# A change to a kernel

A Trainium2 kernel in raw Bass. Each change is traced through the code before it is run; then its result is given, and at the end why.

## The inputs

The reference program's inputs, by name, type and shape:

~~~text
x: float32 [1, 2048, 256]
ctx_1024: float32 [1, 1601, 256]
_lenS2: int32 [1]
L0_xattn_ln_g: float32 [256]
L0_xattn_ln_b: float32 [256]
L0_xattn_Wq: float32 [256, 1024]
L0_xattn_bq: float32 [1024]
L0_xattn_Wk: float32 [256, 1024]
L0_xattn_bk: float32 [1024]
L0_xattn_Wv: float32 [256, 1024]
L0_xattn_bv: float32 [1024]
L0_xattn_Wo: float32 [1024, 256]
L0_xattn_bo: float32 [256]
L0_ffn_gate_w: float32 [8, 256]
L0_ffn_w1: float32 [8, 512, 256]
L0_ffn_w2: float32 [8, 256, 512]
L0_ffn_w3: float32 [8, 512, 256]
~~~

## The kernel

This version passes the check below. Parts that the changes do not touch are left out, as marked.

~~~python
from contextlib import ExitStack
import concourse.bass as bass
from concourse import mybir
P = 128
F32 = mybir.dt.float32
BF16 = mybir.dt.bfloat16
I32 = mybir.dt.int32
U32 = mybir.dt.uint32
ALU = mybir.AluOpType
ACT = mybir.ActivationFunctionType
AX_X = mybir.AxisListType.X
S, D, H, HD = 2048, 256, 16, 64
L = 1601
E, FF = 8, 512
EPS = 1e-5
DT = D // P
KT = -(-L // P)
LP = KT * P
ST = S // P
PAIRS = H // 2
QC = 512
CH = S // QC
QT = QC // P
VW = 2 * HD + 1
BLOCKS = 2 * CH
LAG = 2
PRING = 4
QK_UNITS = 8
# ... lines 29 to 32 left out
class Plan:
    def __init__(self, kt):
        self.kt = kt
        self.gsize = [2] * (kt // 2) + [1] * (kt % 2)
        self.groups = len(self.gsize)
        self.pool_groups = (1, self.groups // 2 + 1)
        self.dve_groups = tuple(m for m in range(self.groups) if m not in self.pool_groups)
# ... lines 40 to 70 stand in the diff
    def row_block(self, s):
        i, m = divmod(s, self.groups)
        return i + 1 if m == self.groups - 2 else None
    def hook_slot(self, k):
        return self.groups * (1 + k // 2) + (0, 2)[k % 2]
    def v_tiles(self, v):
        return range(4 * v, min(4 * v + 4, self.kt))
    def unit_block(self, u):
        kind, c = divmod(u, 4)
# ... lines 80 to 92 left out
def need(eng, sem, index, per, count, least=0):
    if isinstance(index, int):
        if per * index + count > 0:
            eng.wait_ge(sem, per * index + count)
    else:
        assert per * least + count > 0
        eng.wait_ge(sem, index * per + count)
def hi_half(ap):
    return ap.bitcast(BF16)
def build(nc, x, ctx_in, length, g, b, w_pairs, b_pairs, bv_cols, wo, bo, gate, w_exp, rope, keypos, consts, out):
    o_dram = nc.dram_tensor("attention_out", [S, H * HD], F32, kind="Internal").ap()
    x_slots = nc.dram_tensor("expert_inputs", [MT * P, 2 * D], BF16, kind="Internal").ap()
    y_slots = nc.dram_tensor("expert_outputs", [MT * P, D], F32, kind="Internal").ap()
    with ExitStack() as whole:
        def sem(name):
            return whole.enter_context(nc.semaphore(name))
        def maker(stack):
            def sb(name, shape, dt=F32):
                return stack.enter_context(nc.sbuf_tensor(name, shape, dt))
            def pb(name, shape, dt=F32):
                return stack.enter_context(nc.psum_tensor(name, shape, dt))
            return sb, pb
        sb, _ = maker(whole)
# ... lines 116 to 118 left out
        ident_b = sb("ident_b", [P, P], BF16)
# ... lines 120 to 125 left out
        with ExitStack() as upto_attend:
            sb, _ = maker(upto_attend)
            XH = sb("XH", [P, DT, S], BF16)
            XL = sb("XL", [P, DT, S], BF16)
            CHI = sb("CHI", [P, DT, LP], BF16)
            CLO = sb("CLO", [P, DT, LP], BF16)
# ... lines 132 to 138 left out
            bqk = sb("bqk", [P, 2])
# ... lines 140 to 143 left out
def prepare(nc, sem, maker, have):
# ... lines 145 to 149 left out
    w32, w_hi, w_lo, bqk, w_loaded, w_hi_made, w_lo_made = (have[k] for k in (
        "w32", "w_hi", "w_lo", "bqk", "w_loaded", "w_hi_made", "w_lo_made"))
    XH, XL, CHI, CLO, ropeq, ropek, invalid, validc, ident_b, eps_col, ident = (have[k] for k in (
        "XH", "XL", "CHI", "CLO", "ropeq", "ropek", "invalid", "validc", "ident_b", "eps_col", "ident"))
    NT = KT + ST
    with ExitStack() as ctx:
        sb, pb = maker(ctx)
# ... lines 157 to 164 left out
        groups = [(r, t, min(t + GN, z)) for r, (a, z) in enumerate(rounds) for t in range(a, z, GN)]
# ... lines 166 to 204 left out
        turns = [(CHI, CLO, d, t, min(4, KT - t), 0) for t in range(0, KT, 4) for d in range(DT)]
        turns += [(XH, XL, d, t, min(4, ST - t), KT) for t in range(0, ST, 4) for d in range(DT)]
        C_TURNS = sum(at == 0 for *_, at in turns)
        with nc.Block() as block:
# ... lines 209 to 228 left out
            def _(act):
# ... lines 230 to 254 left out
                for n, (r, t, z) in enumerate(groups[:C_GROUPS]):
                    for j in range(t, z):
                        ins = act.activation(Z[:, j, :], Z[:, j, :], ACT.Identity, scale=rstd[:, n, j - t:j - t + 1],
                                             bias=shift[:, n, j - t:j - t + 1])
# ... lines 259 to 275 left out
            def _(dve):
# ... lines 277 to 305 left out
                def mask(n):
                    hi, lo, d, t, k, at = turns[n]
# ... lines 308 to 310 left out
                def low(n):
                    hi, lo, d, t, k, at = turns[n]
                    dve.wait_ge(hi_made, n + 1)
                    dve.tensor_tensor(lo[:, d, t * P:(t + k) * P], T32[:, n % NS, 0:k * P],
                                      hi[:, d, t * P:(t + k) * P], ALU.subtract).then_inc(lo_made, 1)
# ... lines 316 to 343 left out
            def _(pool):
# ... lines 345 to 353 left out
                pool.tensor_tensor(w_lo[:], w32[:], w_hi[:], ALU.subtract).then_inc(w_lo_made, 1)
# ... lines 355 to 382 left out
def attend(nc, sem, maker, have):
    XH, XL, CHI, CLO, ropeq, ropek, invalid, validc, ident_b = (have[k] for k in (
        "XH", "XL", "CHI", "CLO", "ropeq", "ropek", "invalid", "validc", "ident_b"))
    w_pairs, b_pairs, o_dram = (have[k] for k in ("w_pairs", "b_pairs", "o_dram"))
    w32, w_hi, w_lo, bqk, w_loaded, w_hi_made, w_lo_made = (have[k] for k in (
        "w32", "w_hi", "w_lo", "bqk", "w_loaded", "w_hi_made", "w_lo_made"))
    length = have["length"].unsqueeze(0)
    with ExitStack() as ctx:
        sb, pb = maker(ctx)
        Q1 = [sb(f"Q1_{a}", [P, S], BF16) for a in range(2)]
# ... lines 393 to 401 stand in the diff
        by_cos = sb("by_cos", [P, QC])
        by_sin = sb("by_sin", [P, QC])
        turned_raw = sb("turned_raw", [P, QC])
        turned = sb("turned", [P, 2, QC])
# ... lines 406 to 412 stand in the diff
        o_sum = sb("o_sum", [P, QT, HD])
# ... lines 414 to 437 stand in the diff
        rden_made = sem("rden_made")
        o_summed = sem("o_summed")
        o_made = sem("o_made")
# ... lines 441 to 446 stand in the diff
            program(PAIRS - 1, True)
        with nc.Block() as block:
            @block.tensor
            def _(pe):
                def program(pl):
                    def project(pair, u, least=0):
# ... lines 453 to 463 stand in the diff
                            steps = [(w, z, d) for d in range(DT) for w, z in ((w_hi, hi), (w_hi, lo), (w_lo, hi))]
                            for j, (w, z, d) in enumerate(steps):
                                ins = pe.matmul(pj[:, 0:n], w[:, kind, d, :], z[:, d, cols], start=j == 0, stop=j == len(steps) - 1)
                        else:
                            for k, t in enumerate(pl.v_tiles(u - QK_UNITS)):
                                steps = [(z, w, d) for d in range(DT) for z, w in ((CHI, w_hi), (CHI, w_lo), (CLO, w_hi))]
# ... lines 470 to 477 stand in the diff
                        if m == 0:
# ... lines 479 to 503 stand in the diff
                        a, _ = set_of(i)
                        if s in (0, pl.groups * CH):
# ... lines 506 to 512 left out
                        for j, (n, t) in enumerate(pl.tiles_of(s)):
                            hi = hi_half(prob[:, s % PRING, j, :])
                            for qt in range(QT):
                                at = (qt % 2) * VW
                                pe.matmul(pv[:, qt // 2, at:at + VW], hi[:, 2 * qt * P + 1:2 * (qt + 1) * P:2], VV[a][:, t, :],
                                          start=t == 0 and qt % 2 == 0, stop=False, skip_group_check=True)
# ... lines 519 to 555 stand in the diff
                for_key_count(pe, length, program)
            @block.scalar
            def _(act):
                def program(pl):
# ... lines 560 to 595 stand in the diff
                        if 0 <= k - QK_UNITS < pl.v_units:
# ... lines 597 to 607 stand in the diff
                        act.activation(o_raw[:, i % 2, :, :].rearrange("p (b t) v -> p b t v", b=2),
                                       pv[:, :, 0:2 * VW].rearrange("p b (t v) -> p b t v", t=2), ACT.Copy).then_inc(o_copied, 1)
# ... lines 610 to 636 stand in the diff
                            evacuate(0, k)
                        if 0 <= k - QK_UNITS < pl.v_units:
# ... lines 639 to 645 stand in the diff
                for_key_count(act, length, program)
            @block.vector
            def _(dve):
# ... lines 649 to 655 stand in the diff
                        kind, cols, n = pl.unit_block(u)
                        need(dve, cos_done, pair, QK_UNITS, u + 1, least)
                        need(dve, sin_done, pair, QK_UNITS, u + 1, least)
                        need(dve, qk_lo_made, pair, QK_UNITS, u - 1, least)
                        if kind == 0:
                            dve.tensor_tensor(turned[:, u % 2, 0:n], by_cos[:, 0:n], by_sin[:, 0:n], ALU.add).then_inc(turn_done, 1)
                            return
                        dve.tensor_tensor(turned_raw[:, 0:n], by_cos[:, 0:n], by_sin[:, 0:n], ALU.add).then_inc(raw_done, 1)
                        need(dve, raw_done, pair, 4, u - 4 + 1, least)
                        if u == 4:
                            dve.tensor_copy(key0[:], turned_raw[:, 0:1]).then_inc(key0_made, 1)
                            need(dve, key0_made, pair, 1, 1, least)
                        dve.scalar_tensor_tensor(out=turned[:, u % 2, 0:n], in0=invalid[:, cols], scalar=key0[:, 0:1],
# ... lines 669 to 694 stand in the diff
                        need(dve, o_copied, p, BLOCKS, i + 1 + 1)
# ... lines 696 to 722 stand in the diff
                    for k in range(pl.units + 2):
                        if 0 <= k - QK_UNITS < pl.v_units:
                            v_lo(0, k - QK_UNITS)
                        if 0 <= k - 2 < QK_UNITS:
# ... lines 727 to 737 stand in the diff
                for_key_count(dve, length, program)
            @block.gpsimd
            def _(pool):
                def program(pl):
                    def split_weights(pair, least=0):
                        need(pool, w_hi_made, pair, 1, 1, least)
                        pool.tensor_tensor(w_lo[:], w32[:], w_hi[:], ALU.subtract).then_inc(w_lo_made, 1)
                    def sines(pair, u, least=0):
                        kind, cols, n = pl.unit_block(u)
                        need(pool, swapped[u % 4], pair, 64 * 2, 64 * (u // 4 + 1), least)
                        need(pool, turn_done, pair, QK_UNITS, u, least)
                        pool.tensor_tensor(by_sin[:, 0:n], q32s[:, u % 4, 0:n], (ropeq, ropek)[kind][:, 1, cols], ALU.mult).then_inc(sin_done, 1)
                    def qk_lo(pair, u, least=0):
                        kind, cols, n = pl.unit_block(u)
# ... lines 752 to 765 stand in the diff
                        need(pool, rden_made, p, BLOCKS, i + 1)
                        pool.tensor_tensor(o_sum[:], o_raw[:, i % 2, :, 0:HD], o_raw[:, i % 2, :, HD:2 * HD], ALU.add).then_inc(o_summed, 1)
                        need(pool, o_summed, p, BLOCKS, i + 1)
                        need(pool, o_stored[i % 2], p, 16 * BLOCKS // 2, 16 * (i // 2 + 1))
                        pool.tensor_tensor(o_out[:, i % 2, :, :], o_sum[:], rden[:, i % 2, :].unsqueeze(2).to_broadcast([P, QT, HD]),
                                           ALU.mult).then_inc(o_made, 1)
# ... lines 772 to 778 stand in the diff
                        for s in range(LAG, BLOCKS * pl.groups + LAG):
                            slot(p, s, last)
                            if not last:
                                if s == pl.groups - 1:
                                    split_weights(p + 1, 1)
                                for k in range(pl.units + 2):
                                    if s == pl.hook_slot(k):
                                        hooks(p + 1, k, 1)
                    pool.sem_inc(o_made, 2)
                    for k in range(QK_UNITS + 3):
                        if 0 <= k - 1 < QK_UNITS:
# ... lines 790 to 795 stand in the diff
                for_key_count(pool, length, program)
            @block.sync
            def _(sp):
# ... lines 799 to 805 stand in the diff
                                sp.dma_start(q32s[a:a + 32, u % 4, 0:n], q32[z:z + 32, u % 4, 0:n]).then_inc(swapped[u % 4], 16)
                    def load_q(pair, a):
                        need(sp, qk_lo_made, pair, QK_UNITS, 4, 0 if isinstance(pair, int) else 1)
                        r = slice(a * HD, (a + 1) * HD)
                        sp.dma_start(Q1[a][0:HD, :], next_hi[0][r, :]).then_inc(q_loaded[a], 16)
# ... lines 811 to 822 stand in the diff
                    def store(p, i):
# ... lines 824 to 826 left out
                        sp.dma_start(rows[:, :, bass.ds(p * P + a * HD, HD)], o_out[:, i % 2, :, :]).then_inc(o_stored[i % 2], 16)
# ... lines 828 to 846 left out
                    for i in range(2):
                        sp.sem_inc(o_stored[i], 16)
# ... lines 849 to 859 left out
def experts(nc, sem, maker, have):
    x, gate, w_exp, o_dram, out, wo_hi, wo_lo, bob = (have[k] for k in (
        "x", "gate", "w_exp", "o_dram", "out", "wo_hi", "wo_lo", "bob"))
    ident, ident_b, eps_col, rank8, cst, x_slots, y_slots, zeroed = (have[k] for k in (
        "ident", "ident_b", "eps_col", "rank8", "cst", "x_slots", "y_slots", "zeroed"))
    with ExitStack() as both:
        sb, _ = maker(both)
# ... lines 867 to 873 left out
def project_out(nc, sem, maker, have):
# ... lines 875 to 880 left out
    with ExitStack() as ctx:
        sb, pb = maker(ctx)
# ... lines 883 to 911 left out
        with nc.Block() as block:
# ... lines 913 to 919 left out
            def _(act):
# ... lines 921 to 926 left out
                for step in range(STEPS):
                    t = step
                    if t < ST:
# ... lines 930 to 932 left out
                        act.activation(OH[:, t % 2, :, :], ot[t % 2][:].rearrange("p b k c -> p (b k) c"), ACT.Copy).then_inc(oh_made, 1)
                    t = step - 2
                    if 0 <= t < ST:
                        act.wait_ge(mv_made, t + 1)
                        act.activation(std[:, t % 2:t % 2 + 1], mv[:, t % 2, 1:2], ACT.Sqrt, bias=eps_col[:]).then_inc(sd_made, 1)
                    t = step - 4
                    if 0 <= t < ST:
# ... lines 940 to 942 left out
                        act.activation(YF[:, t % 2, :, :], yt[:, 0:DT, :], ACT.Copy).then_inc(yf_made, 1)
# ... lines 944 to 1036 left out
    cst, rank8, ident_b, x_slots, y_slots, zeroed = (have[k] for k in ("cst", "rank8", "ident_b", "x_slots", "y_slots", "zeroed"))
    at = P + KT + E
# ... lines 1039 to 1046 left out
        sb, pb = maker(ctx)
# ... lines 1048 to 1060 left out
        slot = sb("slot", [P, 2, ST], U32)
# ... lines 1062 to 1085 left out
        py = [pb(f"py{i}", [P, 512]) for i in range(2)]
# ... lines 1087 to 1124 left out
                def turn(q, tiles_, last):
                    for j in tiles_:
                        if not last or j + 2 < tiles_.stop:
                            load(j + 2, q)
                        store(j - 1, q)
# ... lines 1130 to 1156 left out
                def turn(q, tiles_, last):
                    for j in tiles_:
                        silu(j, q)
                        results(j - 1, q)
# ... lines 1161 to 1272 left out
                def low(i, q=0):
                    need(dve, hid_made, q, TURN, i + 1 + 1)
                    dve.tensor_tensor(hid_lo[:, i % 2, :], hid[:, i % 2, :], hi_half(hid[:, i % 2, :])[:, 1::2],
                                      ALU.subtract).then_inc(hid_lo_made, 1)
# ... lines 1277 to 1280 left out
                def turn(q, tiles_, last):
                    for j in tiles_:
                        turn_low(j - 1, q)
                        hidden(j, q)
                        if not last or j + 1 < tiles_.stop:
                            turn_x(j + 1, q)
                        low(j, q)
# ... lines 1288 to 1351 left out
                def turn(q, tiles_, last):
                    def owner_of(j):
                        return pe.value_load(owner[0:1, bass.ds(q * TURN + j, 1)], min_val=0, max_val=E - 1)
                    before, mine = owner_of(0), owner_of(1)
                    for j in tiles_:
                        up(mine, 0, j, q)
                        turn_hidden(j - 1, q)
                        up(mine, 1, j, q)
                        if not last or j + 1 < tiles_.stop:
                            turn_x(j + 1, q)
                        down(before, j - 1, q)
                        if j + 1 < tiles_.stop:
                            before, mine = mine, owner_of(j + 1)
# ... lines 1365 to 1389 left out
    order = np.concatenate([np.arange(0, HD, 2), np.arange(1, HD, 2)])
    cols = (np.arange(H)[:, None] * HD + order[None, :]).reshape(-1)
# ... lines 1392 to 1406 left out
    key = np.arange(LP, dtype=np.float32)
# ... lines 1408 to 1425 left out
~~~

## The check

Each version is built for the chip and then run in the instruction-level simulator with its race detector on. The run must end, and the outputs must be finite and agree with the reference within bounds. A version can fail by a data race, a semaphore race, a deadlock, NaN or inf, wrong values, a read of memory that it has not written, or a refusal by the build. The simulator fills memory that was never written with NaN and refuses most reads of bytes that still belong to an earlier tile.

## Change 1, to the kernel above

~~~diff
--- before.py
+++ after.py
@@ -40,31 +40,37 @@
         self.kc = kt * P // 4
         self.v_units = -(-kt // 4)
         self.units = QK_UNITS + self.v_units
-        if kt * P <= 3 * 512:
-            self.width = -(-kt * P // 3)
-            self.parts = [[min(j * self.width, kt * P - self.width)] for j in range(3)]
-            self.part_slots = 3
-        else:
-            self.width = -(-L // 4)
-            self.parts = [[2 * h * self.width, (2 * h + 1) * self.width] for h in range(2)]
-            self.part_slots = 1
-        self.block_parts = QT * len(self.parts)
-        order = [m % self.groups for m in range(-2, self.groups - 2)]
-        each = [self.block_parts // self.groups] * self.groups
-        for j in sorted(range(self.groups), key=lambda j: order[j] not in self.pool_groups)[:self.block_parts % self.groups]:
-            each[j] += 1
-        self.parts_at = [list(range(sum(each[:j]), sum(each[:j + 1]))) for j in range(self.groups)]
+        self.pad = self.units % 2
+        self.lead = self.units + self.pad
+        self.turns = BLOCKS * kt + self.lead
+        self.first_part = self.groups - 6
+        self.places = [self.placed(last) for last in (False, True)]
+    def placed(self, last):
+        place, at = {}, self.lead
+        for s in range(BLOCKS * self.groups + LAG):
+            for n, t in self.tiles_of(s):
+                place["tile", n] = at
+                at += 1
+            for u in range(self.units):
+                if s == self.hook_slot(u) and not last:
+                    place["unit", u] = at
+                    at += 1 + self.pad * (u == self.units - 1)
+        return place
+    def tile_place(self, n, last):
+        return self.places[last]["tile", n]
+    def unit_place(self, u):
+        return self.places[False]["unit", u]
+    def v_before(self, place):
+        for v in range(self.v_units):
+            if self.unit_place(QK_UNITS + v) == place - 2:
+                return v
+        return None
     def tiles_of(self, s):
         i, m = divmod(s, self.groups)
         return [(self.kt * i + 2 * m + j, 2 * m + j) for j in range(self.gsize[m])]
     def parts_of(self, s):
         i, m = divmod(s, self.groups)
-        ahead, at = (2, m - self.groups + 2) if m >= self.groups - 2 else (1, m + 2)
-        return [(i + ahead, n // len(self.parts), n % len(self.parts)) for n in self.parts_at[at]]
-    def part_banks(self, qt, h):
-        n = len(self.parts[h])
-        first = (len(self.parts) * qt + h) % self.part_slots * n
-        return range(first, first + n)
+        return [(i + 1 + (self.first_part + qt < 0), qt) for qt in range(QT) if (self.first_part + qt) % self.groups == m]
     def column_block(self, s):
         i, m = divmod(s, self.groups)
         return i + 1 if m == self.groups - 3 else None
@@ -393,9 +399,11 @@
         Q2 = [sb(f"Q2_{a}", [HD + 1, S], BF16) for a in range(2)]
         K1 = [sb(f"K1_{a}", [P, LP], BF16) for a in range(2)]
         K2 = [sb(f"K2_{a}", [HD + 1, LP], BF16) for a in range(2)]
+        KD = [sb(f"KD_{a}", [P, LP // 2], BF16) for a in range(2)]
         VV = [sb(f"VV_{a}", [P, KT, VW], BF16) for a in range(2)]
         next_hi = [sb("next_q_hi", [P, S], BF16), sb("next_k_hi", [P, LP], BF16)]
         next_lo = [sb("next_q_lo", [P, S], BF16), sb("next_k_lo", [P, LP], BF16)]
+        next_kd = sb("next_kd", [P, LP // 2], BF16)
         next_v = sb("next_v", [P, 2, KT, VW], BF16)
         q32 = sb("q32", [P, 4, QC])
         q32s = sb("q32s", [P, 4, QC])
@@ -406,7 +414,8 @@
         key0 = sb("key0", [P, 1])
         prob = sb("prob", [P, PRING, 2, QC])
         prob_lo = sb("prob_lo", [P, PRING, 2, QC], BF16)
-        part_max = sb("part_max", [P, 2, QT, 3])
+        above = sb("above", [P, 2, 2, LP // 4])
+        part_max = sb("part_max", [P, 2, QT])
         max_col = sb("max_col", [P, QT], BF16)
         o_raw = sb("o_raw", [P, 2, QT, VW])
         rden = sb("rden", [P, 2, QT])
@@ -414,24 +423,24 @@
         o_out = sb("o_out", [P, 2, QT, HD])
         sc = [pb(f"sc{i}", [P, QC]) for i in range(2)]
         pv = pb("pv", [P, 2, 512])
-        mx = pb("mx", [P, 3, 512])
-        pj = pb("pj", [P, 512])
-        pj_ready = sem("pj_ready")
-        pj_read_act = sem("pj_read_act")
+        mx_first = pb("mx_first", [P, 2, 512])
+        mx_diff = pb("mx_diff", [P, 2, 512])
+        unit_ready = sem("unit_ready")
+        sc_read = sem("sc_read")
         swapped = [sem(f"swapped{i}") for i in range(4)]
         cos_done, sin_done, raw_done, turn_done = sem("cos_done"), sem("sin_done"), sem("raw_done"), sem("turn_done")
         key0_made = sem("key0_made")
-        qk_hi_made, qk_lo_made = sem("qk_hi_made"), sem("qk_lo_made")
-        v_hi_made, v_lo_made = sem("v_hi_made"), sem("v_lo_made")
+        qk_hi_made, qk_lo_made, kd_made = sem("qk_hi_made"), sem("qk_lo_made"), sem("kd_made")
+        v_lo_made = sem("v_lo_made")
         q_loaded = [sem("q_loaded0"), sem("q_loaded1")]
         k_loaded = [sem("k_loaded0"), sem("k_loaded1")]
         v_loaded = [sem("v_loaded0"), sem("v_loaded1")]
         ones_made = sem("ones_made")
         scores_ready = sem("scores_ready")
-        exp_done = sem("exp_done")
         lo_dve, lo_pool = sem("lo_dve"), sem("lo_pool")
         pv_done = sem("pv_done")
         part_ready = sem("part_ready")
+        above_made, above_seen = sem("above_made"), sem("above_seen")
         part_read = sem("part_read")
         col_made, row_ready, row_made = sem("col_made"), sem("row_ready"), sem("row_made")
         o_copied = sem("o_copied")
@@ -441,6 +450,11 @@
         o_stored = [sem("o_stored0"), sem("o_stored1")]
         def set_of(block_):
             return block_ // CH % 2, block_ % CH
+        def unit_read(eng, pl, pair, u, least=0):
+            if isinstance(pair, int):
+                eng.wait_ge(sc_read, u + 1)
+            else:
+                need(eng, sc_read, pair, pl.turns, pl.unit_place(u) + 1 - pl.turns, least)
         def body(program, loop_engine):
             with loop_engine.Fori(0, PAIRS - 1) as p:
                 program(p, False)
@@ -453,11 +467,19 @@
                         if u == 0:
                             need(pe, w_hi_made, pair, 1, 1, least)
                             need(pe, w_lo_made, pair, 1, 1, least)
-                            need(pe, v_lo_made, pair, pl.v_units, 0, least)
-                        elif u <= QK_UNITS:
-                            need(pe, pj_read_act, pair, QK_UNITS, u, least)
+                        if isinstance(pair, int):
+                            place = u
+                            if u >= 2:
+                                pe.wait_ge(sc_read, u - 1)
+                            if u >= QK_UNITS + 2:
+                                pe.wait_ge(v_lo_made, u - QK_UNITS - 1)
                         else:
-                            need(pe, v_lo_made, pair, pl.v_units, u - QK_UNITS, least)
+                            place = pl.unit_place(u)
+                            need(pe, sc_read, pair, pl.turns, place - 1 - pl.turns, least)
+                            v = pl.v_before(place)
+                            if v is not None:
+                                need(pe, v_lo_made, pair, pl.v_units, v + 1, least)
+                        pj = sc[place % 2]
                         if u < QK_UNITS:
                             kind, cols, n = pl.unit_block(u)
                             hi, lo = ((XH, XL), (CHI, CLO))[kind]
@@ -470,8 +492,8 @@
                                 for j, (z, w, d) in enumerate(steps):
                                     ins = pe.matmul(pj[:, k * P:(k + 1) * P], z[:, d, t * P:(t + 1) * P], w[:, 2, d, :],
                                                     start=j == 0, stop=j == len(steps) - 1)
-                        ins.then_inc(pj_ready, 1)
-                    def scores(p, s):
+                        ins.then_inc(unit_ready, 1)
+                    def scores(p, s, last):
                         i, m = divmod(s, pl.groups)
                         a, c = set_of(i)
                         q = slice(c * QC, (c + 1) * QC)
@@ -479,25 +501,36 @@
                             need(pe, row_made, p, BLOCKS, i + 1)
                         for n, t in pl.tiles_of(s):
                             k = slice(t * P, (t + 1) * P)
-                            need(pe, exp_done, p, BLOCKS * pl.kt, n + 1)
-                            pe.matmul(sc[n % 2][:], K1[a][:, k], Q1[a][:, q], start=True, stop=False)
-                            pe.matmul(sc[n % 2][:], K2[a][:, k], Q2[a][:, q], start=False, stop=True).then_inc(scores_ready, 1)
-                    def part(p, b_, qt, h):
+                            place = pl.tile_place(n, last)
+                            need(pe, sc_read, p, pl.turns, place - 1)
+                            v = None if last else pl.v_before(place)
+                            if v is not None:
+                                need(pe, v_lo_made, p, pl.v_units, pl.v_units + v + 1)
+                            if s < LAG and n < 2:
+                                need(pe, v_lo_made, p, pl.v_units, pl.v_units)
+                            pe.matmul(sc[place % 2][:], K1[a][:, k], Q1[a][:, q], start=True, stop=False)
+                            pe.matmul(sc[place % 2][:], K2[a][:, k], Q2[a][:, q], start=False, stop=True).then_inc(scores_ready, 1)
+                    def part(p, b_, qt):
                         a, c = set_of(b_)
-                        if c == 0 and qt == 0 and h == 0:
+                        n = QT * b_ + qt
+                        if c == 0 and qt == 0:
                             need(pe, q_loaded[a], p, 48, 48 * (1 + b_ // BLOCKS))
-                            need(pe, k_loaded[a], p, 48, 48 * (1 + b_ // BLOCKS))
-                        if qt == 0 and h == 0:
+                            need(pe, k_loaded[a], p, 64, 64 * (1 + b_ // BLOCKS))
+                        if qt == 0:
                             need(pe, row_made, p, BLOCKS, b_)
-                        need(pe, part_read, p, BLOCKS * pl.block_parts, pl.block_parts * b_ + len(pl.parts) * qt + h + 1)
-                        for bank, k0 in zip(pl.part_banks(qt, h), pl.parts[h]):
-                            ins = pe.matmul(mx[:, bank, 0:pl.width], Q1[a][:, c * QC + qt * P:c * QC + (qt + 1) * P],
-                                            K1[a][:, k0:k0 + pl.width], start=True, stop=True)
+                        need(pe, above_made, p, BLOCKS * QT, n)
+                        need(pe, part_read, p, BLOCKS * QT, n)
+                        cols = slice(c * QC + qt * P, c * QC + (qt + 1) * P)
+                        for h in range(2):
+                            keys = slice(h * pl.kc, (h + 1) * pl.kc)
+                            pe.matmul(mx_diff[:, h, 0:pl.kc], Q1[a][HD:P, cols], KD[a][HD:P, keys], start=True, stop=True)
+                            ins = pe.matmul(mx_first[:, h, 0:pl.kc], Q1[a][0:HD, cols], K1[a][0:HD, keys], start=True, stop=True)
                         ins.then_inc(part_ready, 1)
                     def max_row(p, b_):
+                        need(pe, above_made, p, BLOCKS * QT, QT * (b_ + 1))
                         need(pe, col_made, p, BLOCKS, b_ + 1)
                         for qt in range(QT):
-                            ins = pe.matmul(mx[0:1, 0, qt * P:(qt + 1) * P], max_col[:, qt:qt + 1], ident_b[:], start=True, stop=True)
+                            ins = pe.matmul(mx_diff[0:1, 0, qt * P:(qt + 1) * P], max_col[:, qt:qt + 1], ident_b[:], start=True, stop=True)
                         ins.then_inc(row_ready, 1)
                     def times_v(p, s):
                         i, m = divmod(s, pl.groups)
@@ -519,37 +552,31 @@
                                 ins = pe.matmul(pv[:, qt // 2, at + HD:at + VW], prob_lo[:, s % PRING, j, qt * P:(qt + 1) * P],
                                                 VV[a][:, t, HD:VW], start=False, stop=t == pl.kt - 1, skip_group_check=True)
                         ins.then_inc(pv_done, 1)
-                    def slot_scores(p, s, last):
+                    def slot(p, s, last):
                         if not (last and s >= BLOCKS * pl.groups):
-                            scores(p, s)
-                    def slot(p, s, last):
+                            scores(p, s, last)
+                        if s >= LAG:
+                            times_v(p, s - LAG)
+                        for u in range(pl.units):
+                            if not last and s == pl.hook_slot(u):
+                                project(p + 1, u, 1)
+                        for b_, qt in pl.parts_of(s):
+                            if not (last and b_ >= BLOCKS):
+                                part(p, b_, qt)
                         if pl.row_block(s) is not None and not (last and pl.row_block(s) >= BLOCKS):
                             max_row(p, pl.row_block(s))
-                        behind = pl.row_block(s) is not None
-                        if behind:
-                            slot_scores(p, s, last)
-                        for n, (b_, qt, h) in enumerate(pl.parts_of(s)):
-                            if not (last and b_ >= BLOCKS):
-                                part(p, b_, qt, h)
-                            if n == 0 and not behind:
-                                slot_scores(p, s, last)
-                        if s >= LAG:
-                            times_v(p, s - LAG)
                     def pair(p, last):
                         for s in range(LAG, BLOCKS * pl.groups + LAG):
                             slot(p, s, last)
-                            for u in range(pl.units):
-                                if not last and s == pl.hook_slot(u):
-                                    project(p + 1, u, 1)
                     pe.sem_inc(pv_done, PRING)
                     for u in range(pl.units):
                         project(0, u)
                     pe.wait_ge(ones_made, 2)
-                    for n in range(pl.block_parts):
-                        part(0, 0, n // len(pl.parts), n % len(pl.parts))
+                    for qt in range(QT):
+                        part(0, 0, qt)
                     max_row(0, 0)
-                    for b_, qt, h in pl.parts_of(-2) + pl.parts_of(-1):
-                        part(0, b_, qt, h)
+                    for b_, qt in pl.parts_of(-1):
+                        part(0, b_, qt)
                     for s in range(LAG):
                         slot(0, s, False)
                     body(pair, pe)
@@ -560,36 +587,39 @@
                     def load_weights(pair, least=0):
                         need(act, w_lo_made, pair, 1, 0, least)
                         act.dma_start(w32[:], w_pairs[bass.ds(pair, 1)].rearrange("a p k c n -> p (a k) c n")).then_inc(w_loaded, 16)
-                        need(act, pj_read_act, pair, QK_UNITS, 0, least)
+                        need(act, sc_read, pair, pl.turns, pl.lead - pl.turns, least)
                         act.dma_start(bqk[:], b_pairs[bass.ds(pair, 1)].rearrange("a p k -> p (a k)")).then_inc(w_loaded, 16)
                     def split_weights(pair, least=0):
                         need(act, w_loaded, pair, 32, 32, least)
-                        need(act, pj_ready, pair, pl.units, 0, least)
+                        need(act, unit_ready, pair, pl.units, 0, least)
                         act.activation(w_hi[:], w32[:], ACT.Copy).then_inc(w_hi_made, 1)
+                    def unit_bank(pair, u):
+                        return sc[(u if isinstance(pair, int) else pl.unit_place(u)) % 2]
                     def evacuate(pair, u, least=0):
                         kind, cols, n = pl.unit_block(u)
-                        need(act, pj_ready, pair, pl.units, u + 1, least)
+                        need(act, unit_ready, pair, pl.units, u + 1, least)
                         need(act, swapped[u % 4], pair, 64 * 2, 64 * (u // 4), least)
                         need(act, turn_done, pair, QK_UNITS, u - 3, least)
-                        act.activation(q32[:, u % 4, 0:n], pj[:, 0:n], ACT.Identity,
-                                       bias=bqk[:, kind:kind + 1]).then_inc(pj_read_act, 1)
+                        act.activation(q32[:, u % 4, 0:n], unit_bank(pair, u)[:, 0:n], ACT.Identity,
+                                       bias=bqk[:, kind:kind + 1]).then_inc(sc_read, 1)
                     def qk_hi(pair, u, least=0):
                         kind, cols, n = pl.unit_block(u)
                         need(act, turn_done, pair, QK_UNITS, u + 1, least)
                         if u in (0, 4):
                             for a in range(2):
-                                need(act, (q_loaded, k_loaded)[kind][a], pair, 48, 0, least)
+                                need(act, (q_loaded, k_loaded)[kind][a], pair, (48, 64)[kind], 0, least)
                         act.activation(next_hi[kind][:, cols], turned[:, u % 2, 0:n], ACT.Copy).then_inc(qk_hi_made, 1)
                     def v_hi(pair, v, least=0):
                         ts = pl.v_tiles(v)
-                        need(act, pj_ready, pair, pl.units, QK_UNITS + v + 1, least)
+                        pj = unit_bank(pair, QK_UNITS + v)
+                        need(act, unit_ready, pair, pl.units, QK_UNITS + v + 1, least)
                         if v == 0:
                             for a in range(2):
                                 need(act, v_loaded[a], pair, 16, 0, least)
-                        for a in range(2):
-                            ins = act.activation(next_v[:, a, ts[0]:ts[-1] + 1, HD:2 * HD],
-                                                 pj[:, 0:len(ts) * P].rearrange("p (t c) -> p t c", c=P)[:, :, a * HD:(a + 1) * HD], ACT.Copy)
-                        ins.then_inc(v_hi_made, 1)
+                        hi = [act.activation(next_v[:, a, ts[0]:ts[-1] + 1, HD:2 * HD],
+                                             pj[:, 0:len(ts) * P].rearrange("p (t c) -> p t c", c=P)[:, :, a * HD:(a + 1) * HD], ACT.Copy)
+                              for a in range(2)]
+                        hi[1].then_inc(sc_read, 2 if v == pl.v_units - 1 and pl.pad else 1)
                     def hooks(pair, k, least=0):
                         if 0 <= k - 2 < QK_UNITS:
                             qk_hi(pair, k - 2, least)
@@ -597,11 +627,17 @@
                             v_hi(pair, k - QK_UNITS, least)
                         if k < QK_UNITS:
                             evacuate(pair, k, least)
-                    def exps(p, s):
+                    def exps(p, s, last):
                         need(act, pv_done, p, BLOCKS * pl.groups, s + 1)
                         for j, (n, t) in enumerate(pl.tiles_of(s)):
                             need(act, scores_ready, p, BLOCKS * pl.kt, n + 1)
-                            act.activation(prob[:, s % PRING, j, :], sc[n % 2][:], ACT.Exp, scale=HD ** -0.5).then_inc(exp_done, 1)
+                            act.activation(prob[:, s % PRING, j, :], sc[pl.tile_place(n, last) % 2][:], ACT.Exp,
+                                           scale=HD ** -0.5).then_inc(sc_read, 1)
+                    def rise(p, b_, qt):
+                        n = QT * b_ + qt
+                        need(act, part_ready, p, BLOCKS * QT, n + 1)
+                        need(act, part_read, p, BLOCKS * QT, n - 1)
+                        act.activation(above[:, n % 2, :, 0:pl.kc], mx_diff[:, :, 0:pl.kc], ACT.Relu).then_inc(above_made, 1)
                     def copy_out(p, i):
                         need(act, pv_done, p, BLOCKS * pl.groups, pl.groups * (i + 1) + PRING)
                         need(act, o_made, p, BLOCKS, i + 1)
@@ -610,27 +646,29 @@
                     def max_row(p, b_):
                         a, c = set_of(b_)
                         need(act, row_ready, p, BLOCKS, b_ + 1)
-                        act.activation(Q2[a][HD:HD + 1, c * QC:(c + 1) * QC], mx[0:1, 0, :], ACT.Copy, scale=-1.0).then_inc(row_made, 1)
+                        act.activation(Q2[a][HD:HD + 1, c * QC:(c + 1) * QC], mx_diff[0:1, 0, :], ACT.Copy, scale=-1.0).then_inc(row_made, 1)
                     def slot(p, s, last):
                         i, m = divmod(s, pl.groups)
+                        if not (last and s >= BLOCKS * pl.groups):
+                            exps(p, s, last)
+                        if m == 1 and s > pl.groups:
+                            copy_out(p, i - 1)
+                        if not last:
+                            if s == LAG:
+                                load_weights(p + 1, 1)
+                            if s == pl.groups - 1:
+                                split_weights(p + 1, 1)
+                            for k in range(pl.units + 2):
+                                if s == pl.hook_slot(k):
+                                    hooks(p + 1, k, 1)
+                        for b_, qt in pl.parts_of(s):
+                            if not (last and b_ >= BLOCKS):
+                                rise(p, b_, qt)
                         if pl.row_block(s) is not None and not (last and pl.row_block(s) >= BLOCKS):
                             max_row(p, pl.row_block(s))
-                        if not (last and s >= BLOCKS * pl.groups):
-                            exps(p, s)
-                        if m == 1 and s > pl.groups:
-                            copy_out(p, i - 1)
                     def pair(p, last):
                         for s in range(LAG, BLOCKS * pl.groups + LAG):
                             slot(p, s, last)
-                            if not last:
-                                if s == LAG:
-                                    load_weights(p + 1, 1)
-                                if s == pl.groups - 1:
-                                    split_weights(p + 1, 1)
-                                for k in range(pl.units + 2):
-                                    if s == pl.hook_slot(k):
-                                        hooks(p + 1, k, 1)
-                    act.sem_inc(exp_done, 2)
                     act.sem_inc(o_copied, 1)
                     for k in range(pl.units + 1):
                         if k < QK_UNITS:
@@ -639,7 +677,11 @@
                             v_hi(0, k - QK_UNITS)
                         if 0 <= k - 3 < QK_UNITS:
                             qk_hi(0, k - 3)
+                    for qt in range(QT):
+                        rise(0, 0, qt)
                     max_row(0, 0)
+                    for b_, qt in pl.parts_of(-1):
+                        rise(0, b_, qt)
                     for s in range(LAG):
                         slot(0, s, False)
                     body(pair, act)
@@ -649,7 +691,7 @@
                 def program(pl):
                     def cosines(pair, u, least=0):
                         kind, cols, n = pl.unit_block(u)
-                        need(dve, pj_read_act, pair, QK_UNITS, u + 1, least)
+                        unit_read(dve, pl, pair, u, least)
                         need(dve, turn_done, pair, QK_UNITS, u, least)
                         dve.tensor_tensor(by_cos[:, 0:n], q32[:, u % 4, 0:n], (ropeq, ropek)[kind][:, 0, cols], ALU.mult).then_inc(cos_done, 1)
                     def turn(pair, u, least=0):
@@ -669,26 +711,26 @@
                                                  in1=turned_raw[:, 0:n], op0=ALU.mult, op1=ALU.add).then_inc(turn_done, 1)
                     def v_lo(pair, v, least=0):
                         ts = pl.v_tiles(v)
-                        need(dve, v_hi_made, pair, pl.v_units, v + 1, least)
+                        unit_read(dve, pl, pair, QK_UNITS + v, least)
+                        pj = sc[(QK_UNITS + v if isinstance(pair, int) else pl.unit_place(QK_UNITS + v)) % 2]
                         for a in range(2):
                             ins = dve.tensor_tensor(next_v[:, a, ts[0]:ts[-1] + 1, 0:HD],
                                                     pj[:, 0:len(ts) * P].rearrange("p (t c) -> p t c", c=P)[:, :, a * HD:(a + 1) * HD],
                                                     next_v[:, a, ts[0]:ts[-1] + 1, HD:2 * HD], ALU.subtract)
                         ins.then_inc(v_lo_made, 1)
-                    def hooks(pair, k, least=0):
-                        if 0 <= k - 1 < QK_UNITS:
-                            cosines(pair, k - 1, least)
-                    def part(p, b_, qt, h):
-                        need(dve, part_ready, p, BLOCKS * pl.block_parts, pl.block_parts * b_ + len(pl.parts) * qt + h + 1)
-                        dve.tensor_reduce(part_max[:, b_ % 2, qt, h:h + 1], mx[:, pl.part_banks(qt, h)[0]:pl.part_banks(qt, h)[-1] + 1, 0:pl.width],
-                                          mybir.AxisListType.XY, ALU.max).then_inc(part_read, 1)
+                    def part(p, b_, qt):
+                        n = QT * b_ + qt
+                        need(dve, above_made, p, BLOCKS * QT, n + 1)
+                        dve.sem_inc(above_seen, 1)
+                        dve.tensor_tensor_reduce(above[:, n % 2, :, 0:pl.kc], mx_first[:, :, 0:pl.kc], above[:, n % 2, :, 0:pl.kc],
+                                                 1.0, -3e38, ALU.add, ALU.max, part_max[:, b_ % 2, qt:qt + 1]).then_inc(part_read, 1)
                     def max_column(p, b_):
-                        need(dve, part_read, p, BLOCKS * pl.block_parts, pl.block_parts * (b_ + 1) + pl.part_slots)
+                        need(dve, part_read, p, BLOCKS * QT, QT * (b_ + 1))
                         need(dve, row_ready, p, BLOCKS, b_)
-                        dve.tensor_reduce(max_col[:], part_max[:, b_ % 2, :, 0:len(pl.parts)], AX_X, ALU.max).then_inc(col_made, 1)
-                    def low(p, s):
+                        dve.tensor_copy(max_col[:], part_max[:, b_ % 2, :]).then_inc(col_made, 1)
+                    def low(p, s, last):
                         g = pl.gsize[s % pl.groups]
-                        need(dve, exp_done, p, BLOCKS * pl.kt, pl.tiles_of(s)[-1][0] + 1 + 2)
+                        need(dve, sc_read, p, pl.turns, pl.tile_place(pl.tiles_of(s)[-1][0], last) + 1)
                         dve.tensor_tensor(prob_lo[:, s % PRING, 0:g, :], prob[:, s % PRING, 0:g, :],
                                           hi_half(prob[:, s % PRING, 0:g, :])[:, :, 1::2], ALU.subtract).then_inc(lo_dve, 1)
                     def inverse(p, i):
@@ -696,27 +738,26 @@
                         dve.reciprocal(rden[:, i % 2, :], o_raw[:, i % 2, :, 2 * HD]).then_inc(rden_made, 1)
                     def slot(p, s, last):
                         i, m = divmod(s, pl.groups)
-                        for b_, qt, h in pl.parts_of(s):
+                        if m in pl.dve_groups and not (last and s >= BLOCKS * pl.groups):
+                            low(p, s, last)
+                        if m == 1 and s > pl.groups:
+                            inverse(p, i - 1)
+                        if not last:
+                            for k in range(pl.units + 2):
+                                if s == pl.hook_slot(k) and 0 <= k - 1 < QK_UNITS:
+                                    cosines(p + 1, k - 1, 1)
+                                if s == pl.hook_slot(k) + 1 and 0 <= k - 1 < QK_UNITS:
+                                    turn(p + 1, k - 1, 1)
+                                if s == pl.hook_slot(k) and 0 <= k - QK_UNITS < pl.v_units:
+                                    v_lo(p + 1, k - QK_UNITS, 1)
+                        for b_, qt in pl.parts_of(s):
                             if not (last and b_ >= BLOCKS):
-                                part(p, b_, qt, h)
+                                part(p, b_, qt)
                         if pl.column_block(s) is not None and not (last and pl.column_block(s) >= BLOCKS):
                             max_column(p, pl.column_block(s))
-                        if m in pl.dve_groups and not (last and s >= BLOCKS * pl.groups):
-                            low(p, s)
-                        if m == 1 and s > pl.groups:
-                            inverse(p, i - 1)
                     def pair(p, last):
                         for s in range(LAG, BLOCKS * pl.groups + LAG):
                             slot(p, s, last)
-                            if not last:
-                                for k in range(pl.units + 2):
-                                    if s == pl.hook_slot(k):
-                                        hooks(p + 1, k, 1)
-                                    if s == pl.hook_slot(k) + 1 and 0 <= k - 1 < QK_UNITS:
-                                        turn(p + 1, k - 1, 1)
-                                    if s == pl.hook_slot(k) + 1 and 0 <= k - QK_UNITS < pl.v_units:
-                                        v_lo(p + 1, k - QK_UNITS, 1)
-                    dve.sem_inc(part_read, pl.part_slots)
                     for a in range(2):
                         dve.memset(K2[a][HD:HD + 1, :], 1.0).then_inc(ones_made, 1)
                         dve.tensor_copy(next_v[:, a, :, 2 * HD], validc[:])
@@ -727,11 +768,11 @@
                             turn(0, k - 2)
                         if 0 <= k - 1 < QK_UNITS:
                             cosines(0, k - 1)
-                    for n in range(pl.block_parts):
-                        part(0, 0, n // len(pl.parts), n % len(pl.parts))
+                    for qt in range(QT):
+                        part(0, 0, qt)
                     max_column(0, 0)
-                    for b_, qt, h in pl.parts_of(-2) + pl.parts_of(-1):
-                        part(0, b_, qt, h)
+                    for b_, qt in pl.parts_of(-1):
+                        part(0, b_, qt)
                     for s in range(LAG):
                         slot(0, s, False)
                     body(pair, dve)
@@ -752,14 +793,22 @@
                         need(pool, qk_hi_made, pair, QK_UNITS, u + 1, least)
                         pool.tensor_tensor(next_lo[kind][:, cols], turned[:, u % 2, 0:n], next_hi[kind][:, cols],
                                           ALU.subtract).then_inc(qk_lo_made, 1)
-                    def low(p, s):
+                    def key_rise(pair, least=0):
+                        need(pool, qk_hi_made, pair, QK_UNITS, QK_UNITS, least)
+                        for a in range(2):
+                            need(pool, k_loaded[a], pair, 64, 0, least)
+                        pool.tensor_tensor(next_kd[:, 0:2 * pl.kc], next_hi[1][:, 2 * pl.kc:4 * pl.kc], next_hi[1][:, 0:2 * pl.kc],
+                                           ALU.subtract).then_inc(kd_made, 1)
+                    def low(p, s, last):
                         g = pl.gsize[s % pl.groups]
-                        need(pool, exp_done, p, BLOCKS * pl.kt, pl.tiles_of(s)[-1][0] + 1 + 2)
+                        need(pool, sc_read, p, pl.turns, pl.tile_place(pl.tiles_of(s)[-1][0], last) + 1)
                         pool.tensor_tensor(prob_lo[:, s % PRING, 0:g, :], prob[:, s % PRING, 0:g, :],
                                            hi_half(prob[:, s % PRING, 0:g, :])[:, :, 1::2], ALU.subtract).then_inc(lo_pool, 1)
                     def hooks(pair, k, least=0):
                         if 0 <= k - 2 < QK_UNITS:
                             qk_lo(pair, k - 2, least)
+                        if k - 2 == QK_UNITS - 1:
+                            key_rise(pair, least)
                         if 0 <= k - 1 < QK_UNITS:
                             sines(pair, k - 1, least)
                     def output(p, i):
@@ -772,7 +821,7 @@
                     def slot(p, s, last):
                         i, m = divmod(s, pl.groups)
                         if m in pl.pool_groups and not (last and s >= BLOCKS * pl.groups):
-                            low(p, s)
+                            low(p, s, last)
                         if m == 1 and s > pl.groups:
                             output(p, i - 1)
                     def pair(p, last):
@@ -790,6 +839,7 @@
                             sines(0, k - 1)
                         if 0 <= k - 3 < QK_UNITS:
                             qk_lo(0, k - 3)
+                    key_rise(0)
                     for s in range(LAG):
                         slot(0, s, False)
                     body(pair, pool)
@@ -799,7 +849,7 @@
                 def program(pl):
                     def swap(pair, u, least=0):
                         kind, cols, n = pl.unit_block(u)
-                        need(sp, pj_read_act, pair, QK_UNITS, u + 1, least)
+                        unit_read(sp, pl, pair, u, least)
                         for h in range(2):
                             for k in range(2):
                                 a, z = HD * h + 32 * k, HD * h + 32 * (1 - k)
@@ -811,12 +861,13 @@
                         sp.dma_start(Q1[a][HD:P, :], next_hi[0][r, :]).then_inc(q_loaded[a], 16)
                         sp.dma_start(Q2[a][0:HD, :], next_lo[0][r, :]).then_inc(q_loaded[a], 16)
                     def load_k(pair, a):
-                        need(sp, qk_lo_made, pair, QK_UNITS, 8, 0 if isinstance(pair, int) else 1)
+                        need(sp, kd_made, pair, 1, 1, 0 if isinstance(pair, int) else 1)
                         n = pl.kt * P
                         r = slice(a * HD, (a + 1) * HD)
                         sp.dma_start(K1[a][0:HD, 0:n], next_hi[1][r, 0:n]).then_inc(k_loaded[a], 16)
                         sp.dma_start(K1[a][HD:P, 0:n], next_lo[1][r, 0:n]).then_inc(k_loaded[a], 16)
                         sp.dma_start(K2[a][0:HD, 0:n], next_hi[1][r, 0:n]).then_inc(k_loaded[a], 16)
+                        sp.dma_start(KD[a][HD:P, 0:n // 2], next_kd[r, 0:n // 2]).then_inc(k_loaded[a], 16)
                     def load_v(pair, a):
                         need(sp, v_lo_made, pair, pl.v_units, pl.v_units, 0 if isinstance(pair, int) else 1)
                         sp.dma_start(VV[a][:, 0:pl.kt, :], next_v[:, a, 0:pl.kt, :]).then_inc(v_loaded[a], 16)
~~~

### Trace

1. The hunks, in order.
 - Plan: three-part tables go; `pad`, `lead`, `turns`, `first_part`, `placed`, `v_before` and a new `parts_of` come in.
 - SBUF: `KD` (two), `next_kd` and `above` added; `part_max` loses a dimension.
 - PSUM: `mx` (3 banks) and `pj` (1) become `mx_first` (2) and `mx_diff` (2). Semaphores `unit_ready`, `sc_read`, `kd_made`, `above_made`, `above_seen` replace four others.
 - `unit_read` helper.
 - PE: `project` and `scores` share `sc`; `part` issues four matmuls; `max_row` writes `mx_diff`; slot order changes.
 - ACT: `sc_read` increments, `rise`, new slot order, `sem_inc(exp_done, 2)` gone.
 - DVE: `tensor_tensor_reduce`, `tensor_copy` for the column, `v_lo` one slot earlier, initial increment of `part_read` gone.
 - Pool: `key_rise`. SP: a fourth K DMA, 64 instead of 48.

2. PSUM space: `sc` 2 + `pv` 2 + `mx_first` 2 + `mx_diff` 2 = 8 banks, exactly the eight that exist. For kt=13, `kc` = 1664/4 = 416 columns, inside one 512-column bank, and four times `kc` is 1664.

3. SBUF space. Growth: `KD` 3328 + `next_kd` 1664 + `above` 6656 - 64 = 11584 bytes. Printed tensors of `attend` with X, C and next buffers come to about 168 KB after the growth. The rope tables, `invalid`, weights and constants are partly in omitted lines. The total cannot be formed; it is a residual risk, since their likely sizes leave only a few KiB under 208 KiB.

4. Place counting, kt=13: `v_units`=4, units=12, pad=0, lead=12, turns=104+12=116. Pair 0's units take places 0..11, tile 0 takes 12. Slot 7 has tiles 13 and 14, at 25 and 26, then unit 0 at 27. Tile 104, the next pair's tile 0, is placed at 12+104+12=128 = turns+lead, which is tile 0 of the next pair. `project(p + 1)` waits `(p+1)*116 + place-1-116`, hence `p*116+place-1`. That count covers places through place-2, the previous user of the bank. All hook slots are below 56 (k=13 gives 51). The last pair's `placed(True)` gives 12+n and no units, as its program has none.

5. Odd units, kt=12: units 11, pad 1, lead 12, turns 108. Could the missing place break a wait? The final `v_hi` does `then_inc(sc_read, 2 ...)`, so the count jumps X to X+2. Both `>= X+1` and `>= X+2` are met after its read, and turns stays even, so bank parity matches between pairs.

6. V banks have a second reader, DVE. A bank is rewritten at place X+2, where `v_before(place)` finds v and PE waits `v_units*(p+1)+v+1`. In the opening run, u=10 waits `v_lo_made >= 1`, u=11 waits 2, and tiles 0 and 1 wait `pl.v_units` through `s < LAG and n < 2`. DVE reads after `unit_read`, so ACT has finished with the bank. No PSUM bank conflict remains here.

7. Does PE order agree with ACT order on `sc`? PE: `scores`, `times_v`, `project`. ACT: `exps`, `copy_out`, `hooks`. Each slot has at most one unit, because `hook_slot` is distinct for each k. `copy_out` at m=1 needs the `times_v` that PE issues in the same slot, after scores that need only older reads. It closes.

8. Opening deadlock question around `v_lo`. DVE k=8: `v_lo(0)` needs ACT `v_hi(0)`, which ACT issues at k=8 before `qk_hi(5)`. ACT at k=7 needs only `turn(4)`, done by DVE at k=6. DVE k=10 needs `v_hi(2)`, behind `qk_hi(6)`, which needs `turn(6)` from DVE k=8. No cycle. In the loop, PE's tile two places after a V unit waits on DVE's `v_lo` of the unit's slot, behind only `low(s)` and cosines of an older unit. No cycle.

9. Part pipeline, kt=13: groups=7, first_part=1, so parts run at m=1..4, column at m=4, row at m=5. Part n waits `above_made >= n` and `part_read >= n`. ACT `rise` waits `part_ready >= n+1` and `part_read >= n-1`, covering reuse of `above[n % 2]`. DVE waits `above_made >= n+1`, which follows `part_ready`, so `mx_first` is complete. The first looped part is s=2, b_=1, qt=1, n=5, so `need`'s positive-count assertion holds with 4.

10. `mx_diff` is also the row buffer. `max_row` waits `above_made >= QT*(b_+1)`; the next block's first part waits `row_made`. At kt=13 the row comes at m=5 and the next part at m=1. With five groups, first_part=-1 puts qt 0 at m=4 after the row at m=3, and `parts_of(-1)` supplies block 1's qt 0. With four groups, qt 0 would sit at m=2 ahead of the same slot's `max_row` and would deadlock. The list of plans is in left-out lines, so nothing printed shows that such a plan exists.

11. Operands. `mx_diff` uses `Q1[HD:P]` and `KD[HD:P]`, both starting at 64 with K=64; the other pair starts at 0. The row tiles write different banks, so the row-tile collision that the Trainium skill's PSUM page warns about does not arise. ACT evacuates fp32. The reduce has one PSUM tensor and one SBUF tensor, within that page's limit of one PSUM tensor input on VectorE. Its output overwrites `above` at the same elements. The accumulated maximum starts at -3e38, finite. The `sem_inc(above_seen, 1)` has no waiter, so it can meet no wait.

12. Mathematics: first + relu(second-first) is the larger key score. Rounding in `next_kd` and omission of `K_lo` shift the maximum slightly, but the same row enters numerator and denominator, so it cancels in the softmax. Keys beyond the length still take key 0 through `invalid`.

13. Who writes `KD` before use? `key_rise` waits eight `qk_hi_made`, reads `next_hi[1]` columns 832..1663 and 0..831, and increments `kd_made`. SP waits it, issues four DMAs, and PE waits 64. Reuse: `key_rise` waits `k_loaded` for both sets at 64*pair, and `qk_hi` at u=4 waits the same.

14. `load_k` no longer waits `qk_lo_made`. Is `next_lo` complete? Pool issues `qk_lo(7)` before `key_rise`. The GPSIMD page makes completion depend on all eight cores, and the tensor engine page calls each Q7 strict FIFO, so each core finished its low share before its share of `key_rise`. `key_rise` itself reads ACT data, not another core's preceding output. The SP waits guarding `KD` overwrite are left out; a block's parts precede its scores on PE.

15. Removed initial increments: `exp_done` and its +2 offsets leave together; `part_read` now uses bare counts. `load_weights` waits `p*turns+lead`, which follows every evacuation using the old `bqk`.

16. No fault is found in the printed lines. The riskiest new access is PE overwriting a V unit's `sc` bank while DVE still reads it; `v = pl.v_before(place)` with its wait closes that. Remaining doubt is SBUF space, the unseen plans, and the form of the new reduce. The forecast is a pass.

Verdict before the run: it passes the check (chance of passing: 72 in 100).

### Result

The version passed the check. It also gave the right result on a Trainium2 chip.

## Why change 1 passed

A near version failed with a data race:

~~~text
RaceCondition: Single-core race (core 0)
WRITE(prob) without proper synchronization with prior op READ(prob) which is Pool instruction #73, but this WRITE is only synchronized with Pool instructions through #72.
Prior Instruction I-22163 :  PL TensorTensor wait:S[sc_read]>=R[Pool_tmp_22160] out=[dt.bfloat16@prob_lo_set+3072:[[4096, 128], [1, 1024]]] in=[dt.float32@prob_set+3072:[[4096, 128], [1, 1024]], dt.bfloat16@prob_set+6145:[[8192, 128], [2, 1024]]] op=AluOpType.subtract  update:S[lo_pool]++1
[cut]
~~~

From that version to this one:

~~~diff
--- before.py
+++ after.py
@@ -55,5 +55,5 @@
                 if s == self.hook_slot(u) and not last:
                     place["unit", u] = at
-                    at += 1
+                    at += 1 + self.pad * (u == self.units - 1)
         return place
     def tile_place(self, n, last):
@@ -441,5 +441,5 @@
         pv_done = sem("pv_done")
         part_ready = sem("part_ready")
-        above_made = sem("above_made")
+        above_made, above_seen = sem("above_made"), sem("above_seen")
         part_read = sem("part_read")
         col_made, row_ready, row_made = sem("col_made"), sem("row_ready"), sem("row_made")
@@ -722,4 +722,5 @@
                         n = QT * b_ + qt
                         need(dve, above_made, p, BLOCKS * QT, n + 1)
+                        dve.sem_inc(above_seen, 1)
                         dve.tensor_tensor_reduce(above[:, n % 2, :, 0:pl.kc], mx_first[:, :, 0:pl.kc], above[:, n % 2, :, 0:pl.kc],
                                                  1.0, -3e38, ALU.add, ALU.max, part_max[:, b_ % 2, qt:qt + 1]).then_inc(part_read, 1)
@@ -861,5 +862,4 @@
                         sp.dma_start(Q2[a][0:HD, :], next_lo[0][r, :]).then_inc(q_loaded[a], 16)
                     def load_k(pair, a):
-                        need(sp, qk_lo_made, pair, QK_UNITS, 8, 0 if isinstance(pair, int) else 1)
                         need(sp, kd_made, pair, 1, 1, 0 if isinstance(pair, int) else 1)
                         n = pl.kt * P
~~~

The place most easily broken is the padded turn when `units` is odd. The last `v_hi` adds 2 to `sc_read`, so every later place must move by one more. `at += 1 + self.pad * (u == self.units - 1)` does that.

Take kt=12: 6 groups, 11 units, pad 1, lead 12, turns 108. The last unit sits in slot 36. Slot 37 holds tiles 74 and 75, and tile 75 gets place 12+75+11+1 = 99, so `low` waits p*108+100. After the read of tile 74 the count is p*108+99.

The near version gave place 98 and waited for 99. Pool could then split both tiles while the exp of the second was still to come. Its message shows this shape: a Pool `TensorTensor` waiting on `sc_read` reads `prob` over 1024 elements (two tiles), and a WRITE of `prob` is ordered only after Pool #72, not #73. The partner is likely the second exp of the slot that Pool instruction reads; the message does not name it, nor the kt. Its offset 3072 is ring place 3, while slot 37 uses ring place 1, so the slot reported is not slot 37 of the example but one with the same fault.

Neither `above_seen`, which has no printed waiter, nor the dropped `qk_lo_made` wait orders `prob`. The rule comes from the code: each wait's count must be one that is met only after the increment it needs.

The trace in hindsight. The forecast was right. Step 5 decided it: it took the odd case and found that X to X+2 meets both waits and that turns stays even. It did not quote the pad term in `placed` nor test Pool's `low` after the last unit, where the near version broke; step 16 named the V bank instead as riskiest. One figure is false: step 3 gives about 168 KB for the printed tensors with the X, C and next buffers, which sum to about 158 KB; its growth of 11584 bytes is right, and the verdict does not turn on the sum. Steps 3, 10 and 14 leaned on left-out lines: the rest of SBUF, the list of plans, the waits guarding `KD`. The pass settles that the build finds the space and accepts the new reduce, and that no plan it ran deadlocks. The chip run gave the right result too; a four-group plan is not run as far as shown.

To carry over. When one semaphore counts turns of several kinds and one increment adds an extra step for parity, recount the first consumer's wait after that step, for an odd number of units, and check that it needs the last tile's own increment.
